# A change to a kernel

A Trainium2 kernel in Tile for eight cores. Each change is traced through the code before it is run; then its result is given, and at the end why.

## The reference

~~~python
import numpy as np
import jax
import jax.numpy as jnp
def _softmax(x, axis=-1):
    return jax.nn.softmax(x, axis=axis)
def _gelu(x):
    return jax.nn.gelu(x, approximate=True)
def _silu(x):
    return jax.nn.silu(x)
def _sigmoid(x):
    return jax.nn.sigmoid(x)
def _layernorm(x, axis=-1, eps=1e-05):
    m = jnp.mean(x, axis=axis, keepdims=True)
    v = jnp.var(x, axis=axis, keepdims=True)
    return (x - m) / jnp.sqrt(v + eps)
def _scatter_add(tgt, idx, src, axis=0):
    return tgt.at[idx].add(src)
def _segment_sum(src, seg, n):
    return jax.ops.segment_sum(src, seg, n)
kernel_name = 'mk_conv_preact_d1_conv_nchw384_r2_1af4f1'
def setup_float32(seed: int=0):
    np.random.seed(seed)
    _w = jnp.asarray
    def _rec_inputs():
        import jax
        import jax.numpy as jnp
        _gk = jax.random.key(0)
        x = -0.0003483 + 1 * jax.random.normal(jax.random.fold_in(_gk, 1), (16, 192, 48, 48), jnp.float32)
        return x
    x = _rec_inputs()
    def _L0_conv_setup():
        import jax, jax.numpy as jnp
        import numpy as np
        EPS = 1e-12
        key = jax.random.key(0)
        k1, k2, k3 = jax.random.split(key, 3)
        b, c, H, W = (16, 192, 48, 48)
        heads = 8
        x = jax.random.normal(k1, (b, c, H, W), dtype=jnp.float32)
        w_qkv = jax.random.normal(k2, (c, 3 * c), dtype=jnp.float32) / np.sqrt(c)
        temperature = jnp.ones((1, heads, 1, 1), dtype=jnp.float32)
        w_out = jax.random.normal(k3, (c, c), dtype=jnp.float32) / np.sqrt(c)
        b_out = jnp.zeros((c,), dtype=jnp.float32)
        return {'x': x, 'w_qkv': w_qkv, 'temperature': temperature, 'w_out': w_out, 'b_out': b_out}
    _L0_conv_all = _L0_conv_setup()
    _L0_conv_in = {k: v for k, v in _L0_conv_all.items() if k in ('w_qkv', 'temperature', 'w_out', 'b_out')}
    del _L0_conv_all
    return {'x': x, 'L0_conv_w_qkv': _L0_conv_in['w_qkv'], 'L0_conv_temperature': _L0_conv_in['temperature'], 'L0_conv_w_out': _L0_conv_in['w_out'], 'L0_conv_b_out': _L0_conv_in['b_out']}
def reference_float32(x, L0_conv_w_qkv, L0_conv_temperature, L0_conv_w_out, L0_conv_b_out):
    import jax
    import jax.numpy as jnp
    def _L0_conv_ref(x, w_qkv, temperature, w_out, b_out):
        import jax, jax.numpy as jnp
        import numpy as np
        EPS = 1e-12
        b, c, H, W = x.shape
        h = temperature.shape[1]
        d = c // h
        n = H * W
        xt = x.reshape(b, c, n).transpose(0, 2, 1)
        qkv = xt @ w_qkv
        q, k, v = jnp.split(qkv, 3, axis=-1)
        q = q.reshape(b, n, h, d).transpose(0, 2, 1, 3)
        k = k.reshape(b, n, h, d).transpose(0, 2, 3, 1)
        v = v.reshape(b, n, h, d).transpose(0, 2, 1, 3)
        q = q / jnp.maximum(jnp.sqrt(jnp.sum(q * q, axis=-2, keepdims=True)), EPS)
        k = k / jnp.maximum(jnp.sqrt(jnp.sum(k * k, axis=-1, keepdims=True)), EPS)
        k = k * temperature
        attn = jnp.einsum('bhpn,bhnq->bhpq', k, q)
        attn = jax.nn.softmax(attn, axis=-1)
        out = jnp.einsum('bhnp,bhpq->bhnq', v, attn)
        out = out.transpose(0, 2, 1, 3).reshape(b, n, c)
        out = out @ w_out + b_out
        out = out.transpose(0, 2, 1).reshape(b, c, H, W)
        return out
    def _gn(v, G=32, eps=1e-05):
        B_, C_, H_, W_ = v.shape
        g = v.reshape(B_, G, C_ // G, H_, W_)
        m = jnp.mean(g, axis=(2, 3, 4), keepdims=True)
        s = jnp.var(g, axis=(2, 3, 4), keepdims=True)
        return ((g - m) / jnp.sqrt(s + eps)).reshape(v.shape)
    def _ln_c(v, eps=1e-06):
        m = jnp.mean(v, axis=1, keepdims=True)
        s = jnp.var(v, axis=1, keepdims=True)
        return (v - m) / jnp.sqrt(s + eps)
    def _ln_t(v, eps=1e-05):
        m = jnp.mean(v, axis=-1, keepdims=True)
        s = jnp.var(v, axis=-1, keepdims=True)
        return (v - m) / jnp.sqrt(s + eps)
    def _to_tokens(v):
        B_, C_, H_, W_ = v.shape
        return v.reshape(B_, C_, H_ * W_).transpose(0, 2, 1)
    def _from_tokens(t, like):
        B_, C_, H_, W_ = like.shape
        return t.transpose(0, 2, 1).reshape(B_, C_, H_, W_)
    x = x + _L0_conv_ref(_gn(x), L0_conv_w_qkv, L0_conv_temperature, L0_conv_w_out, L0_conv_b_out)
    return x
_drawn_inputs = setup_float32
def setup_float32(seed=0):
    import zlib
    import numpy as np
    out = dict(_drawn_inputs(seed))
    spreads = {'L0_conv_temperature': (1.0, 0.2), 'L0_conv_b_out': (0.0, 0.1)}
    factors = {}
    for name, (base, spread) in spreads.items():
        noise = np.random.default_rng([zlib.crc32(name.encode()), seed]).standard_normal(out[name].shape)
        drawn = base * np.exp(spread * noise) if base else spread * noise
        out[name] = jnp.asarray(drawn.astype(out[name].dtype))
    for name, factor in factors.items():
        out[name] = (out[name] * factor).astype(out[name].dtype)
    return out
def setup_inputs():
    return {k: jnp.asarray(v).astype(jnp.bfloat16) for k, v in setup_float32(0).items()}
def reference(**inputs):
    out = reference_float32(**{k: v.astype(jnp.float32) for k, v in inputs.items()})
    return jax.tree.map(lambda v: v.astype(jnp.bfloat16), out)
~~~

## The kernel

This version passes the check below.

~~~python
import numpy as np
import ml_dtypes
from concourse import mybir
from concourse import bass
from concourse.libnrt import (
    PhysicalAddress,
    get_dma_mask_from_physical,
    logical_to_physical_core_id,
)
BF = mybir.dt.bfloat16
F32 = mybir.dt.float32
ALU = mybir.AluOpType
ACTF = mybir.ActivationFunctionType
ENG = mybir.EngineType
AX = mybir.AxisListType
PSUM = bass.MemoryType.PSUM
NB = 2
N = 2304
CH = 96
NBLK = N // 128
CUTS = [0, 256, 768, 1280, 1792, N]
PIECES = len(CUTS) - 1
LSC = 2.0**24
BIG = 2.0**46
ROWK = float(np.sqrt(1.0 / (72.0 * N)))
def input_shard_spec():
    return {"x": (("core_a", "core_b", "hbm"), None, None, None)}
def _senders(arm):
    base = arm.logical - arm.logical % 8
    dst = logical_to_physical_core_id(base, arm.node_id_4)
    masks = {}
    for r in range(1, 8):
        src = logical_to_physical_core_id(base + r, arm.node_id_4)
        masks[r] = get_dma_mask_from_physical(src, dst)
    pa = PhysicalAddress.from_phys(dst, node_id=arm.node_id_4)
    return masks, dict(pid=pa.pnc, routing_id=pa.rid)
def _constants(nc):
    ident = np.eye(CH, dtype=np.float32)
    grp = np.arange(CH) // 6
    same = (grp[:, None] == grp[None, :]).astype(np.float32)
    f32 = np.concatenate([ident, same / (6.0 * N)], axis=1)
    hsel = (np.arange(CH)[None, :] // 24 == np.arange(4)[:, None]).astype(np.float32)
    b16 = np.zeros((CH, 5 * CH), np.float32)
    b16[:, 0:CH] = same
    b16[:, CH : 2 * CH] = same - 12.0 * ident
    b16[0, 2 * CH : 3 * CH] = 1.0
    b16[1:5, 2 * CH : 3 * CH] = hsel
    for t in range(2):
        b16[0, (3 + t) * CH : (4 + t) * CH] = -BIG
        b16[1:5, (3 + t) * CH : (4 + t) * CH] = BIG * hsel
    bf = lambda a: np.ascontiguousarray(a).astype(ml_dtypes.bfloat16)
    return (
        nc.inline_tensor(bf(ident), name="tab_id"),
        nc.inline_tensor(np.ascontiguousarray(f32), name="tab_f32"),
        nc.inline_tensor(bf(b16), name="tab_b16"),
    )
def kernel(tc, ins, outs):
    nc = tc.nc
    x, wqkv, temp = ins["x"], ins["L0_conv_w_qkv"], ins["L0_conv_temperature"]
    wout, bout = ins["L0_conv_w_out"], ins["L0_conv_b_out"]
    xv = x.rearrange("b (t p) h w -> b p t (h w)", t=2)
    ov = outs[0].rearrange("b (t p) h w -> b p t (h w)", t=2)
    tab_i, tab_f, tab_b = _constants(nc)
    with (
        tc.sbuf_pool(name="cst", bufs=1) as cst,
        tc.sbuf_pool(name="big", bufs=1) as big,
        tc.sbuf_pool(name="wk", bufs=2) as wk,
        tc.tile_pool(name="ps", bufs=2, space=PSUM) as ps,
    ):
        recv = []
        for b in range(NB):
            for p in range(PIECES):
                w = CUTS[p + 1] - CUTS[p]
                recv.append([big.tile([CH, 2, w], BF, name=f"recv{b}_{p}_{r}") for r in range(7)])
        flat = [t for row in recv for t in row]
        nc.scalar.preload_act_table_set("natural_log_exp_and_others")
        xs = [big.tile([CH, 2, N], BF, name=f"x{b}") for b in range(NB)]
        for a, e in ((0, 256), (256, 512), (512, 1024), (1024, 1536), (1536, 2048), (2048, N)):
            nc.sync.dma_start(out=xs[0][:, :, a:e], in_=xv[0, :, :, a:e])
        identb = cst.tile([CH, CH], BF, name="identb")
        nc.scalar.dma_start(out=identb[:], in_=tab_i[:])
        tf = cst.tile([CH, 2 * CH], F32, name="tf")
        nc.sync.dma_start(out=tf[:], in_=tab_f[:])
        tb = cst.tile([CH, 5 * CH], BF, name="tb")
        nc.sync.dma_start(out=tb[:], in_=tab_b[:])
        wsb = cst.tile([CH, 2, 576], BF, name="wsb")
        nc.sync.dma_start(out=wsb[:], in_=wqkv.rearrange("(t p) j -> p t j", t=2))
        tmp = cst.tile([CH, 8], BF, name="tmp")
        bo = cst.tile([1, 192], BF, name="bo")
        with nc.allow_non_contiguous_dma(reason="eight values on every partition"):
            nc.gpsimd.dma_start(
                out=tmp[:], in_=temp.rearrange("a h c d -> a (h c d)").to_broadcast([CH, 8])
            )
        nc.gpsimd.dma_start(out=bo[:], in_=bout.rearrange("(a j) -> a j", a=1))
        wo = cst.tile([CH, 2, 192], BF, name="wo")
        nc.sync.dma_start(out=wo[:], in_=wout.rearrange("(t p) j -> p t j", t=2))
        for a, e in ((0, N // 2), (N // 2, N)):
            nc.sync.dma_start(out=xs[1][:, :, a:e], in_=xv[1, :, :, a:e])
        pid = nc.sync.partition_id()
        identf = tf[:, 0:CH]
        bd = tf[:, CH : 2 * CH]
        rowc = tb[:, 0 : 2 * CH].rearrange("p (k c) -> p k c", k=2)
        warm = cst.tile([128, 256], BF, name="warm")
        nc.vector.memset(warm[:], 0.0)
        xts = []
        for b in range(NB):
            xt = big.tile([128, NBLK, 193], BF, name=f"xt{b}")
            nc.vector.memset(xt[:, :, 192:193], 1.0)
            xts.append(xt)
        ones = cst.tile([CH, CH], BF, name="ones")
        nc.gpsimd.memset(ones[:], 1.0)
        epsc = cst.tile([CH, 3], F32, name="epsc")
        nc.gpsimd.memset(epsc[:, 0:1], 1e-5)
        nc.gpsimd.memset(epsc[:, 1:2], float(np.log(2.0) * 12))
        nc.gpsimd.memset(epsc[:, 2:3], 2.0**-63)
        res = [
            [big.tile([CH, 2, CUTS[p + 1] - CUTS[p]], BF, name=f"res{b}_{p}") for p in range(PIECES)]
            for b in range(NB)
        ]
        wvt = cst.tile([CH, 2, 192], BF, name="wvt")
        wkt = cst.tile([CH, 2, 192], BF, name="wkt")
        for i in range(2):
            nc.gpsimd.tensor_tensor(
                wkt[:, i].rearrange("p (h d) -> p h d", h=8),
                wsb[:, i, 192:384].rearrange("p (h d) -> p h d", h=8),
                tmp[:].rearrange("p (h a) -> p h a", a=1).to_broadcast([CH, 8, 24]),
                ALU.mult,
            )
        gt = [None, None]
        def gram_unit(b, k, m, eng):
            xt = xts[b]
            if k == 0:
                gt[b] = ps.tile([CH, 386], F32, name=f"g{b}", tag="g", bufs=2)
            g = gt[b]
            pt = ps.tile([128, 4, 2, CH], BF, name="pt", tag="py", bufs=2)
            def tr():
                for j in range(m):
                    for t in range(2):
                        nc.tensor.transpose(
                            pt[:, j, t, :],
                            xs[b][:, t, (k + j) * 128 : (k + j + 1) * 128],
                            identb[:],
                        )
            def ev():
                dst = xt[:, k : k + m, 0:192]
                src = pt[:, 0:m].rearrange("p m t c -> p m (t c)")
                if eng == "v":
                    nc.vector.tensor_copy(dst, src)
                else:
                    nc.scalar.copy(dst, src)
            def mm():
                for j in range(k, k + m):
                    sp = j == NBLK - 1
                    nc.tensor.matmul(
                        g[:, 0:193], lhsT=xt[:, j, 0:CH], rhs=xt[:, j], start=j == 0, stop=sp,
                        skip_group_check=True,
                    )
                    nc.tensor.matmul(
                        g[:, 289:386], lhsT=xt[:, j, CH:192], rhs=xt[:, j, CH:193],
                        start=False, stop=sp, skip_group_check=True,
                    )
            return tr, ev, mm
        def weights():
            pv = ps.tile([CH, 2, 2, CH], BF, name="pv", tag="t", bufs=2)
            for t in range(2):
                for ct in range(2):
                    nc.tensor.transpose(
                        pv[:, t, ct, :],
                        wsb[:, ct, 384 + CH * t : 384 + CH * (t + 1)],
                        identb[:],
                    )
            nc.scalar.copy(wvt[:].rearrange("p t (c k) -> p t c k", c=2), pv[:])
        def chain(b, fill):
            g = gt[b]
            sb = wk.tile([CH, 2], BF, name="sb")
            st = wk.tile([CH, 2, 2], F32, name="st")
            junk = wk.tile([CH, CH], BF, name="junk")
            raw = wk.tile([CH, CH], F32, name="raw")
            scol = g[:, 192:386].rearrange("p (t c) -> p t c", t=2)[:, :, 0:1]
            scol = bass_cols(g)
            nc.vector.tensor_copy(sb[:], scol)
            nc.scalar.copy(raw[:], g[:, CH:192])
            nc.vector.tensor_copy(st[:, 0, :], scol)
            for t in range(2):
                nc.vector.scalar_tensor_tensor(
                    junk[:], g[:, 289 * t : 289 * t + CH], 1.0, identf, ALU.mult, ALU.mult,
                    accum_out=st[:, 1, t : t + 1],
                )
            rp = ps.tile([1, 2, 2, CH], F32, name="rp", tag="sm", bufs=2)
            for t in range(2):
                nc.tensor.matmul(
                    rp[:, :, t, :], lhsT=sb[:, t : t + 1], rhs=rowc, start=True, stop=True,
                    skip_group_check=True,
                )
            nc.tensor.matmul(
                g[:, 193:289], lhsT=raw[:], rhs=identf, start=False, stop=False,
                skip_group_check=True,
            )
            so = ps.tile([CH, 2, 2], F32, name="so", tag="sm", bufs=2)
            nc.tensor.matmul(so[:], lhsT=bd, rhs=st[:], start=True, stop=True)
            rw = wk.tile([1, 2, 2, CH], BF, name="rw")
            nc.scalar.activation(rw[:], rp[:], ACTF.Copy, scale=ROWK)
            fill("v")
            dv = wk.tile([CH, 2], F32, name="dv")
            mv = wk.tile([CH, 2], F32, name="mv")
            nm = wk.tile([CH, 2], BF, name="nm")
            nc.vector.tensor_scalar(mv[:], so[:, 0, :], -1.0, None, ALU.mult)
            nc.vector.scalar_tensor_tensor(
                dv[:], mv[:], -1.0, mv[:], ALU.mult, ALU.mult
            )
            nc.vector.tensor_tensor(dv[:], dv[:], so[:, 1, :], ALU.add)
            nc.scalar.activation(dv[:], dv[:], ACTF.Ln, bias=epsc[:, 0:1])
            nc.scalar.activation(dv[:], dv[:], ACTF.Exp, scale=-0.5)
            nc.vector.tensor_copy(nm[:], mv[:])
            fill("v")
            for k in range(2):
                ra, rb = rw[:, k], rw[:, 1 - k]
                rbf = rb.rearrange("p t c -> p (t c)")
                nc.tensor.matmul(
                    g[:, 0:192], lhsT=ra[:, 0], rhs=rbf, start=False, stop=False,
                    skip_group_check=True,
                )
                nc.tensor.matmul(
                    g[:, 193:289], lhsT=ra[:, 1], rhs=rb[:, 0], start=False, stop=False,
                    skip_group_check=True,
                )
                nc.tensor.matmul(
                    g[:, 289:385], lhsT=ra[:, 1], rhs=rb[:, 1], start=False, stop=k == 1,
                    skip_group_check=True,
                )
            gs = wk.tile([CH, 2, 192], BF, name="gs")
            nc.vector.tensor_scalar(gs[:, 0], g[:, 0:192], dv[:, 0:1], None, ALU.mult)
            nc.scalar.mul(gs[:, 1], g[:, 193:385], dv[:, 1:2])
            fill("a")
            tq = wk.tile([CH, 2, 192], BF, name="tq")
            pr = wk.tile([CH, 2, 384], BF, name="pr")
            pts = []
            for i in range(2):
                pt = ps.tile([CH, 384], F32, name="ptt", tag="t", bufs=2)
                for j in range(2):
                    nc.tensor.matmul(
                        pt[:], lhsT=gs[:, j, CH * i : CH * (i + 1)], rhs=wsb[:, j, 0:384],
                        start=j == 0, stop=j == 1,
                    )
                pts.append(pt)
            sp = ps.tile([CH, 386], F32, name="sp", tag="sm", bufs=2)
            nc.tensor.matmul(
                sp[:, 0:192], lhsT=tb[0:5, 2 * CH : 3 * CH], rhs=tb[0:5, 3 * CH : 5 * CH],
                start=True, stop=False, skip_group_check=True,
            )
            for i in range(2):
                nc.scalar.mul(tq[:, i], pts[i][:, 0:192], dv[:, i : i + 1])
                nc.vector.scalar_tensor_tensor(
                    pr[:, i], pts[i][:], dv[:, i : i + 1], wsb[:, i, 0:384], ALU.mult, ALU.mult
                )
            fill("a")
            for i in range(2):
                for t in range(2):
                    nc.tensor.matmul(
                        sp[:, CH * t : CH * (t + 1)],
                        lhsT=wkt[:, i, CH * t : CH * (t + 1)],
                        rhs=tq[:, i, CH * t : CH * (t + 1)],
                        start=False, stop=False, skip_group_check=True,
                    )
            for i in range(2):
                nc.tensor.matmul(
                    sp[:, 192:384], lhsT=ones[:], rhs=pr[:, i, 0:192],
                    start=False, stop=False, skip_group_check=True,
                )
                for t in range(2):
                    nc.tensor.matmul(
                        sp[:, 384 + t : 385 + t],
                        lhsT=pr[:, i, 192 + CH * t : 192 + CH * (t + 1)], rhs=ones[:, 0:1],
                        start=False, stop=(i == 1 and t == 1), skip_group_check=True,
                    )
            fill("v")
            nr = wk.tile([CH, 194], F32, name="nr")
            nc.scalar.activation(nr[:], sp[:, 192:386], ACTF.Ln, scale=LSC, bias=epsc[:, 2:3])
            nc.scalar.activation(nr[:], nr[:], ACTF.Exp, scale=-0.5, bias=epsc[:, 1:2])
            rk = wk.tile([CH, 2], F32, name="rk")
            nrk = wk.tile([CH, 2], F32, name="nrk")
            lo = wk.tile([CH, 2, CH], F32, name="lo")
            lj = wk.tile([CH, 2, CH], F32, name="lj")
            ng = wk.tile([CH, 2], F32, name="ng")
            ex = wk.tile([CH, 2, CH], BF, name="ex")
            sm = wk.tile([CH, 2], F32, name="smx")
            aa = wk.tile([CH, 2, CH], BF, name="aa")
            nc.vector.tensor_scalar(nrk[:], nr[:, 192:194], 1e12, -1.0, ALU.min, ALU.mult)
            nc.vector.scalar_tensor_tensor(
                lo[:].rearrange("p t c -> p (t c)"), nr[:, 0:192], 1e12, sp[:, 0:192],
                ALU.min, ALU.mult,
            )
            nc.vector.tensor_scalar(rk[:], nr[:, 192:194], 1e12, None, ALU.min)
            fill("a")
            for t in range(2):
                nc.vector.tensor_scalar(
                    lj[:, t], lo[:, t], nrk[:, t : t + 1], None, ALU.mult, ALU.min,
                    accum_out=ng[:, t : t + 1],
                )
                nc.scalar.activation(
                    ex[:, t], lo[:, t], ACTF.Exp, scale=rk[:, t : t + 1],
                    bias=ng[:, t : t + 1], accum_out=sm[:, t : t + 1],
                )
            for t in range(2):
                nc.vector.reciprocal(sm[:, t : t + 1], sm[:, t : t + 1])
                nc.vector.tensor_scalar(aa[:, t], ex[:, t], sm[:, t : t + 1], None, ALU.mult)
            fill("v")
            cp = ps.tile([CH, 2, 192], F32, name="cp", tag="sm", bufs=2)
            for t in range(2):
                nc.tensor.matmul(
                    cp[:, t], lhsT=aa[:, t], rhs=wvt[:, t], start=True, stop=True,
                    skip_group_check=True,
                )
            ct = wk.tile([CH, 2, 192], BF, name="ct")
            nc.scalar.copy(ct[:, 0], cp[:, 0])
            nc.vector.tensor_copy(ct[:, 1], cp[:, 1])
            fill("a")
            ms = wk.tile([CH, 2, 192], BF, name="ms")
            mp = ps.tile([CH, 2, 192], F32, name="mp", tag="t", bufs=2)
            for i in range(2):
                for t in range(2):
                    nc.tensor.matmul(
                        mp[:, i], lhsT=ct[:, t, CH * i : CH * (i + 1)], rhs=wo[:, t],
                        start=t == 0, stop=t == 1, skip_group_check=True,
                    )
            nc.vector.tensor_scalar(ms[:, 0], mp[:, 0], dv[:, 0:1], None, ALU.mult)
            nc.scalar.mul(ms[:, 1], mp[:, 1], dv[:, 1:2])
            fill("v")
            bp = ps.tile([CH, 2], F32, name="bp", tag="sm", bufs=2)
            for t in range(2):
                nc.tensor.matmul(
                    bp[:, t : t + 1], lhsT=bo[:, CH * t : CH * (t + 1)], rhs=ones[0:1, 0:1],
                    start=True, stop=False, skip_group_check=True,
                )
                for i in range(2):
                    nc.tensor.matmul(
                        bp[:, t : t + 1], lhsT=ms[:, i, CH * t : CH * (t + 1)],
                        rhs=nm[:, i : i + 1], start=False, stop=i == 1, skip_group_check=True,
                    )
            bias = wk.tile([CH, 2], F32, name="bias")
            nc.vector.tensor_copy(bias[:], bp[:])
            outp[b] = (ms, bias)
        def bass_cols(g):
            return g[:, 192:386:193]
        outp = [None, None]
        def apply(b, p):
            ms, bias = outp[b]
            rt = res[b][p]
            lo, hi = CUTS[p], CUTS[p + 1]
            w = hi - lo
            ys = []
            for t in range(2):
                y = ps.tile([CH, 512], F32, name="y", tag="py", bufs=2)
                for i in range(2):
                    nc.tensor.matmul(
                        y[:, 0:w], lhsT=ms[:, i, CH * t : CH * (t + 1)], rhs=xs[b][:, i, lo:hi],
                        start=i == 0, stop=(i == 1 and t == 0),
                    )
                if t:
                    nc.tensor.matmul(
                        y[:, 0:w], lhsT=identb[:], rhs=xs[b][:, t, lo:hi], start=False, stop=True,
                    )
                ys.append(y)
            nc.vector.scalar_tensor_tensor(
                rt[:, 0], ys[0][:, 0:w], bias[:, 0:1], xs[b][:, 0, lo:hi], ALU.add, ALU.add
            )
            nc.scalar.activation(rt[:, 1], ys[1][:, 0:w], ACTF.Identity, bias=bias[:, 1:2])
        def send(cc, b, p):
            s = b * PIECES + p
            for arm in tc.SwitchCoreId([ENG.Pool], n=256):
                masks, to = _senders(arm)
                r = arm.logical % 8
                if r:
                    far = masks[r] != 0xFFFF
                    cc.remote_dma(
                        recv[s][r - 1][:], res[b][p][:], remote_sem=cc.sems[2 * s + far],
                        dma_engine_mask=masks[r], **to,
                    )
                else:
                    if s == 0:
                        cc.wait_entry_barrier(synchronizes=[])
                    for far in range(2):
                        rs = [q for q in masks if (masks[q] != 0xFFFF) == bool(far)]
                        cc.wait_inc(
                            cc.sems[2 * s + far],
                            sum(bin(masks[q]).count("1") for q in rs),
                            acquire=[recv[s][q - 1][:] for q in rs],
                        )
        def store(b, p, rs):
            s = b * PIECES + p
            lo, hi = CUTS[p], CUTS[p + 1]
            for r in rs:
                src = recv[s][r - 1] if r else res[b][p]
                nc.sync.dma_start(out=ov[2 * r + b, :, :, lo:hi], in_=src[:], cond=(pid == 0))
        with tc.collective(
            replica_groups=[list(range(8))], shared_outs=[t[:] for t in flat],
            sems=2 * NB * PIECES,
        ) as cc:
            with tc.manual_schedule(engines={ENG.PE, ENG.DVE, ENG.Activation}):
                wp = ps.tile([128, 256], F32, name="wp", tag="t", bufs=2)
                for _ in range(8):
                    nc.tensor.matmul(wp[:], lhsT=warm[:, 0:128], rhs=warm[:], start=True, stop=True)
                k, prev = 0, None
                for m in (2, 2, 4, 4, 4, 2):
                    tr, ev, mm = gram_unit(0, k, m, "v")
                    tr()
                    ev()
                    if prev:
                        prev()
                    prev = mm
                    k += m
                prev()
                weights()
                units = [gram_unit(1, 2 * u, 2, "v") for u in range(0)]
                state = dict(u=0, prev=None)
                def fill0(eng):
                    if state["prev"]:
                        state["prev"]()
                        state["prev"] = None
                    if state["u"] < NBLK // 2:
                        tr, ev, mm = gram_unit(1, 2 * state["u"], 2, eng)
                        tr()
                        ev()
                        state["prev"] = mm
                        state["u"] += 1
                chain(0, fill0)
                todo = list(range(PIECES))
                def piece(b):
                    p = todo.pop(0)
                    apply(b, p)
                    send(cc, b, p)
                    store(b, p, range(8))
                piece(0)
                piece(0)
                while state["prev"] or state["u"] < NBLK // 2:
                    fill0("a")
                cnt = [0]
                def fill1(eng):
                    cnt[0] += 1
                    if todo and cnt[0] % 2 == 0:
                        piece(0)
                chain(1, fill1)
                while todo:
                    piece(0)
                todo = list(range(PIECES))
                while todo:
                    piece(1)
~~~

## The check

Each version is built for the chip and then run in the instruction-level simulator with its race detector on. The run must end, and the outputs must be finite and agree with the reference within bounds. A version can fail by a data race, a semaphore race, a deadlock, NaN or inf, wrong values, a read of memory that it has not written, or a refusal by the build. The simulator fills memory that was never written with NaN and refuses most reads of bytes that still belong to an earlier tile. Tile gives a tile its slot at its first write; tiles of one tag take their slots in the order in which the code first writes them, while other ready work may be reordered; a deadlock over slots is found when the kernel is built. The race detector takes semaphore waits and drains, with what follows from them, as order. Queue order serves between TensorE's matmuls and transposes, except in the row-tile case below; on another engine it does not order a compute instruction's write after an earlier compute instruction's read, whatever the distance. It also counts as data races, when nothing orders them, two engines on one PSUM bank and 32-partition quadrant, reads included; two matmuls from different row tiles of one tiling mode into one bank and quadrant; and two Pool instructions in which different Q7 cores both read or both write the same 16 partitions, the cores being counted from each operand's start partition. A wait on an engine's compute instruction covers its earlier compute instructions. Most reads of SBUF or PSUM bytes last written under another tensor's name are refused, padding included.

## Change 1, to the kernel above

~~~diff
--- before.py
+++ after.py
@@ -20,6 +20,7 @@
 NBLK = N // 128
 CUTS = [0, 256, 768, 1280, 1792, N]
 PIECES = len(CUTS) - 1
+GROUPS = ((1, 2, 3), (4, 5, 6, 7))
 LSC = 2.0**24
 BIG = 2.0**46
 ROWK = float(np.sqrt(1.0 / (72.0 * N)))
@@ -59,7 +60,7 @@
     x, wqkv, temp = ins["x"], ins["L0_conv_w_qkv"], ins["L0_conv_temperature"]
     wout, bout = ins["L0_conv_w_out"], ins["L0_conv_b_out"]
     xv = x.rearrange("b (t p) h w -> b p t (h w)", t=2)
-    ov = outs[0].rearrange("b (t p) h w -> b p t (h w)", t=2)
+    ov = outs[0].rearrange("(r b) (t p) h w -> b p r t (h w)", b=NB, t=2)
     tab_i, tab_f, tab_b = _constants(nc)
     with (
         tc.sbuf_pool(name="cst", bufs=1) as cst,
@@ -71,7 +72,7 @@
         for b in range(NB):
             for p in range(PIECES):
                 w = CUTS[p + 1] - CUTS[p]
-                recv.append([big.tile([CH, 2, w], BF, name=f"recv{b}_{p}_{r}") for r in range(7)])
+                recv.append([big.tile([CH, len(g), 2, w], BF, name=f"recv{b}_{p}_{g[0]}") for g in GROUPS])
         flat = [t for row in recv for t in row]
         nc.scalar.preload_act_table_set("natural_log_exp_and_others")
         xs = [big.tile([CH, 2, N], BF, name=f"x{b}") for b in range(NB)]
@@ -126,158 +127,174 @@
                 tmp[:].rearrange("p (h a) -> p h a", a=1).to_broadcast([CH, 8, 24]),
                 ALU.mult,
             )
-        gt = [None, None]
-        def gram_unit(b, k, m, eng):
-            xt = xts[b]
-            if k == 0:
-                gt[b] = ps.tile([CH, 386], F32, name=f"g{b}", tag="g", bufs=2)
-            g = gt[b]
-            pt = ps.tile([128, 4, 2, CH], BF, name="pt", tag="py", bufs=2)
-            def tr():
-                for j in range(m):
+        ga, gb = [None, None], [None, None]
+        class Unit:
+            def __init__(self, b, k, m):
+                self.b, self.k, self.m = b, k, m
+            def tr(self):
+                self.pt = ps.tile([128, 2, 2, CH], BF, name="pt", tag="py", bufs=2)
+                for j in range(self.m):
                     for t in range(2):
                         nc.tensor.transpose(
-                            pt[:, j, t, :],
-                            xs[b][:, t, (k + j) * 128 : (k + j + 1) * 128],
+                            self.pt[:, j, t, :],
+                            xs[self.b][:, t, (self.k + j) * 128 : (self.k + j + 1) * 128],
                             identb[:],
                         )
-            def ev():
-                dst = xt[:, k : k + m, 0:192]
-                src = pt[:, 0:m].rearrange("p m t c -> p m (t c)")
+            def ev(self, eng):
+                dst = xts[self.b][:, self.k : self.k + self.m, 0:192]
+                src = self.pt[:, 0 : self.m].rearrange("p m t c -> p m (t c)")
                 if eng == "v":
                     nc.vector.tensor_copy(dst, src)
                 else:
                     nc.scalar.copy(dst, src)
-            def mm():
-                for j in range(k, k + m):
+            def mm(self):
+                b, xt = self.b, xts[self.b]
+                if self.k == 0:
+                    ga[b] = ps.tile([CH, 193], F32, name="ga", tag="ga", bufs=1)
+                    gb[b] = ps.tile([CH, 193], F32, name="gb", tag="gb", bufs=1)
+                for j in range(self.k, self.k + self.m):
                     sp = j == NBLK - 1
                     nc.tensor.matmul(
-                        g[:, 0:193], lhsT=xt[:, j, 0:CH], rhs=xt[:, j], start=j == 0, stop=sp,
+                        ga[b][:], lhsT=xt[:, j, 0:CH], rhs=xt[:, j], start=j == 0, stop=sp,
                         skip_group_check=True,
                     )
                     nc.tensor.matmul(
-                        g[:, 289:386], lhsT=xt[:, j, CH:192], rhs=xt[:, j, CH:193],
-                        start=False, stop=sp, skip_group_check=True,
-                    )
-            return tr, ev, mm
-        def weights():
-            pv = ps.tile([CH, 2, 2, CH], BF, name="pv", tag="t", bufs=2)
+                        gb[b][:, CH:193], lhsT=xt[:, j, CH:192], rhs=xt[:, j, CH:193],
+                        start=j == 0, stop=sp, skip_group_check=True,
+                    )
+        units = [[Unit(b, 2 * u, 2) for u in range(NBLK // 2)] for b in range(NB)]
+        def dummy(k, w=128):
+            for _ in range(k):
+                nc.tensor.matmul(
+                    wp[:, 0:w], lhsT=warm[:, 0:128], rhs=warm[:, 0:w], start=True, stop=True
+                )
+        def pv_tr():
+            pv[0] = ps.tile([CH, 2, 2, CH], BF, name="pv", tag="py", bufs=2)
             for t in range(2):
                 for ct in range(2):
                     nc.tensor.transpose(
-                        pv[:, t, ct, :],
+                        pv[0][:, t, ct, :],
                         wsb[:, ct, 384 + CH * t : 384 + CH * (t + 1)],
                         identb[:],
                     )
-            nc.scalar.copy(wvt[:].rearrange("p t (c k) -> p t c k", c=2), pv[:])
-        def chain(b, fill):
-            g = gt[b]
+        def pv_ev():
+            nc.vector.tensor_copy(wvt[:].rearrange("p t (c k) -> p t c k", c=2), pv[0][:])
+        pv = [None]
+        def chain(b, at):
+            a, bb = ga[b], gb[b]
             sb = wk.tile([CH, 2], BF, name="sb")
             st = wk.tile([CH, 2, 2], F32, name="st")
             junk = wk.tile([CH, CH], BF, name="junk")
             raw = wk.tile([CH, CH], F32, name="raw")
-            scol = g[:, 192:386].rearrange("p (t c) -> p t c", t=2)[:, :, 0:1]
-            scol = bass_cols(g)
-            nc.vector.tensor_copy(sb[:], scol)
-            nc.scalar.copy(raw[:], g[:, CH:192])
-            nc.vector.tensor_copy(st[:, 0, :], scol)
-            for t in range(2):
-                nc.vector.scalar_tensor_tensor(
-                    junk[:], g[:, 289 * t : 289 * t + CH], 1.0, identf, ALU.mult, ALU.mult,
-                    accum_out=st[:, 1, t : t + 1],
-                )
+            nc.scalar.copy(raw[:], a[:, CH:192])
+            nc.scalar.copy(sb[:, 0:1], a[:, 192:193])
+            nc.vector.tensor_copy(st[:, 0, 1:2], bb[:, 192:193])
+            nc.vector.scalar_tensor_tensor(
+                junk[:], bb[:, CH:192], 1.0, identf, ALU.mult, ALU.mult, accum_out=st[:, 1, 1:2]
+            )
+            nc.scalar.copy(sb[:, 1:2], bb[:, 192:193])
+            nc.vector.tensor_copy(st[:, 0, 0:1], a[:, 192:193])
+            nc.vector.scalar_tensor_tensor(
+                junk[:], a[:, 0:CH], 1.0, identf, ALU.mult, ALU.mult, accum_out=st[:, 1, 0:1]
+            )
+            at("stats")
+            nc.tensor.matmul(
+                bb[:, 0:CH], lhsT=raw[:], rhs=identf, start=False, stop=False,
+                skip_group_check=True,
+            )
             rp = ps.tile([1, 2, 2, CH], F32, name="rp", tag="sm", bufs=2)
             for t in range(2):
                 nc.tensor.matmul(
                     rp[:, :, t, :], lhsT=sb[:, t : t + 1], rhs=rowc, start=True, stop=True,
                     skip_group_check=True,
                 )
-            nc.tensor.matmul(
-                g[:, 193:289], lhsT=raw[:], rhs=identf, start=False, stop=False,
-                skip_group_check=True,
-            )
             so = ps.tile([CH, 2, 2], F32, name="so", tag="sm", bufs=2)
             nc.tensor.matmul(so[:], lhsT=bd, rhs=st[:], start=True, stop=True)
             rw = wk.tile([1, 2, 2, CH], BF, name="rw")
             nc.scalar.activation(rw[:], rp[:], ACTF.Copy, scale=ROWK)
-            fill("v")
+            at("so")
             dv = wk.tile([CH, 2], F32, name="dv")
-            mv = wk.tile([CH, 2], F32, name="mv")
+            mq = wk.tile([CH, 2], F32, name="mq")
             nm = wk.tile([CH, 2], BF, name="nm")
-            nc.vector.tensor_scalar(mv[:], so[:, 0, :], -1.0, None, ALU.mult)
-            nc.vector.scalar_tensor_tensor(
-                dv[:], mv[:], -1.0, mv[:], ALU.mult, ALU.mult
-            )
-            nc.vector.tensor_tensor(dv[:], dv[:], so[:, 1, :], ALU.add)
-            nc.scalar.activation(dv[:], dv[:], ACTF.Ln, bias=epsc[:, 0:1])
+            for t in range(2):
+                nc.vector.tensor_scalar(
+                    mq[:, t : t + 1], so[:, 0, t : t + 1], so[:, 0, t : t + 1],
+                    so[:, 1, t : t + 1], ALU.mult, ALU.subtract,
+                )
+            nc.vector.tensor_scalar(nm[:], so[:, 0, :], -1.0, None, ALU.mult)
+            nc.scalar.activation(dv[:], mq[:], ACTF.Ln, scale=-1.0, bias=epsc[:, 0:1])
             nc.scalar.activation(dv[:], dv[:], ACTF.Exp, scale=-0.5)
-            nc.vector.tensor_copy(nm[:], mv[:])
-            fill("v")
+            at("var")
             for k in range(2):
                 ra, rb = rw[:, k], rw[:, 1 - k]
-                rbf = rb.rearrange("p t c -> p (t c)")
-                nc.tensor.matmul(
-                    g[:, 0:192], lhsT=ra[:, 0], rhs=rbf, start=False, stop=False,
-                    skip_group_check=True,
-                )
-                nc.tensor.matmul(
-                    g[:, 193:289], lhsT=ra[:, 1], rhs=rb[:, 0], start=False, stop=False,
-                    skip_group_check=True,
-                )
-                nc.tensor.matmul(
-                    g[:, 289:385], lhsT=ra[:, 1], rhs=rb[:, 1], start=False, stop=k == 1,
-                    skip_group_check=True,
+                nc.tensor.matmul(
+                    a[:, 0:192], lhsT=ra[:, 0], rhs=rb.rearrange("p t c -> p (t c)"),
+                    start=False, stop=k == 1, skip_group_check=True,
+                )
+                nc.tensor.matmul(
+                    bb[:, 0:192], lhsT=ra[:, 1], rhs=rb.rearrange("p t c -> p (t c)"),
+                    start=False, stop=k == 1, skip_group_check=True,
                 )
             gs = wk.tile([CH, 2, 192], BF, name="gs")
-            nc.vector.tensor_scalar(gs[:, 0], g[:, 0:192], dv[:, 0:1], None, ALU.mult)
-            nc.scalar.mul(gs[:, 1], g[:, 193:385], dv[:, 1:2])
-            fill("a")
-            tq = wk.tile([CH, 2, 192], BF, name="tq")
-            pr = wk.tile([CH, 2, 384], BF, name="pr")
-            pts = []
-            for i in range(2):
-                pt = ps.tile([CH, 384], F32, name="ptt", tag="t", bufs=2)
-                for j in range(2):
-                    nc.tensor.matmul(
-                        pt[:], lhsT=gs[:, j, CH * i : CH * (i + 1)], rhs=wsb[:, j, 0:384],
-                        start=j == 0, stop=j == 1,
-                    )
-                pts.append(pt)
+            nc.vector.tensor_scalar(gs[:, 0], a[:, 0:192], dv[:, 0:1], None, ALU.mult)
+            nc.scalar.mul(gs[:, 1], bb[:, 0:192], dv[:, 1:2])
+            dw = wk.tile([CH, 2, 384], BF, name="dw")
+            dk = wk.tile([CH, 2, 192], BF, name="dk")
+            for i in (1, 0):
+                nc.vector.tensor_scalar(
+                    dw[:, i], wsb[:, i, 0:384], dv[:, i : i + 1], None, ALU.mult
+                )
+                nc.scalar.mul(dk[:, i], wkt[:, i], dv[:, i : i + 1])
+            at("gs")
+            tk = ps.tile([CH, 2, 192], F32, name="tk", tag="t", bufs=2)
+            tp = ps.tile([CH, 2, 192], F32, name="tp", tag="t", bufs=2)
+            for dst, c in ((tk, 192), (tp, 0)):
+                for i in range(2):
+                    for j in range(2):
+                        nc.tensor.matmul(
+                            dst[:, i], lhsT=gs[:, j, CH * i : CH * (i + 1)],
+                            rhs=wsb[:, j, c : c + 192], start=j == 0, stop=j == 1,
+                            skip_group_check=True,
+                        )
             sp = ps.tile([CH, 386], F32, name="sp", tag="sm", bufs=2)
             nc.tensor.matmul(
                 sp[:, 0:192], lhsT=tb[0:5, 2 * CH : 3 * CH], rhs=tb[0:5, 3 * CH : 5 * CH],
                 start=True, stop=False, skip_group_check=True,
             )
-            for i in range(2):
-                nc.scalar.mul(tq[:, i], pts[i][:, 0:192], dv[:, i : i + 1])
-                nc.vector.scalar_tensor_tensor(
-                    pr[:, i], pts[i][:], dv[:, i : i + 1], wsb[:, i, 0:384], ALU.mult, ALU.mult
-                )
-            fill("a")
+            at("T")
+            tq = wk.tile([CH, 2, 192], BF, name="tq")
+            prk = wk.tile([CH, 2, 192], BF, name="prk")
+            prq = wk.tile([CH, 2, 192], BF, name="prq")
+            for i in range(2):
+                nc.vector.tensor_tensor(prk[:, i], tk[:, i], dw[:, i, 192:384], ALU.mult)
+            for i in range(2):
+                nc.scalar.copy(tq[:, i], tp[:, i])
+                nc.vector.tensor_tensor(prq[:, i], tq[:, i], dw[:, i, 0:192], ALU.mult)
+            at("pr")
             for i in range(2):
                 for t in range(2):
                     nc.tensor.matmul(
+                        sp[:, 384 + t : 385 + t],
+                        lhsT=prk[:, i, CH * t : CH * (t + 1)], rhs=ones[:, 0:1],
+                        start=False, stop=False, skip_group_check=True,
+                    )
+            for i in range(2):
+                for t in range(2):
+                    nc.tensor.matmul(
                         sp[:, CH * t : CH * (t + 1)],
-                        lhsT=wkt[:, i, CH * t : CH * (t + 1)],
+                        lhsT=dk[:, i, CH * t : CH * (t + 1)],
                         rhs=tq[:, i, CH * t : CH * (t + 1)],
                         start=False, stop=False, skip_group_check=True,
                     )
             for i in range(2):
                 nc.tensor.matmul(
-                    sp[:, 192:384], lhsT=ones[:], rhs=pr[:, i, 0:192],
-                    start=False, stop=False, skip_group_check=True,
-                )
-                for t in range(2):
-                    nc.tensor.matmul(
-                        sp[:, 384 + t : 385 + t],
-                        lhsT=pr[:, i, 192 + CH * t : 192 + CH * (t + 1)], rhs=ones[:, 0:1],
-                        start=False, stop=(i == 1 and t == 1), skip_group_check=True,
-                    )
-            fill("v")
+                    sp[:, 192:384], lhsT=ones[:], rhs=prq[:, i],
+                    start=False, stop=i == 1, skip_group_check=True,
+                )
+            at("norm")
             nr = wk.tile([CH, 194], F32, name="nr")
             nc.scalar.activation(nr[:], sp[:, 192:386], ACTF.Ln, scale=LSC, bias=epsc[:, 2:3])
             nc.scalar.activation(nr[:], nr[:], ACTF.Exp, scale=-0.5, bias=epsc[:, 1:2])
-            rk = wk.tile([CH, 2], F32, name="rk")
             nrk = wk.tile([CH, 2], F32, name="nrk")
             lo = wk.tile([CH, 2, CH], F32, name="lo")
             lj = wk.tile([CH, 2, CH], F32, name="lj")
@@ -285,26 +302,26 @@
             ex = wk.tile([CH, 2, CH], BF, name="ex")
             sm = wk.tile([CH, 2], F32, name="smx")
             aa = wk.tile([CH, 2, CH], BF, name="aa")
-            nc.vector.tensor_scalar(nrk[:], nr[:, 192:194], 1e12, -1.0, ALU.min, ALU.mult)
+            at("rn")
             nc.vector.scalar_tensor_tensor(
                 lo[:].rearrange("p t c -> p (t c)"), nr[:, 0:192], 1e12, sp[:, 0:192],
                 ALU.min, ALU.mult,
             )
-            nc.vector.tensor_scalar(rk[:], nr[:, 192:194], 1e12, None, ALU.min)
-            fill("a")
+            nc.vector.tensor_scalar(nrk[:], nr[:, 192:194], 1e12, -1.0, ALU.min, ALU.mult)
             for t in range(2):
                 nc.vector.tensor_scalar(
                     lj[:, t], lo[:, t], nrk[:, t : t + 1], None, ALU.mult, ALU.min,
                     accum_out=ng[:, t : t + 1],
                 )
                 nc.scalar.activation(
-                    ex[:, t], lo[:, t], ACTF.Exp, scale=rk[:, t : t + 1],
+                    ex[:, t], lj[:, t], ACTF.Exp, scale=-1.0,
                     bias=ng[:, t : t + 1], accum_out=sm[:, t : t + 1],
                 )
+            at("exp")
             for t in range(2):
                 nc.vector.reciprocal(sm[:, t : t + 1], sm[:, t : t + 1])
                 nc.vector.tensor_scalar(aa[:, t], ex[:, t], sm[:, t : t + 1], None, ALU.mult)
-            fill("v")
+            at("aa")
             cp = ps.tile([CH, 2, 192], F32, name="cp", tag="sm", bufs=2)
             for t in range(2):
                 nc.tensor.matmul(
@@ -312,27 +329,28 @@
                     skip_group_check=True,
                 )
             ct = wk.tile([CH, 2, 192], BF, name="ct")
-            nc.scalar.copy(ct[:, 0], cp[:, 0])
-            nc.vector.tensor_copy(ct[:, 1], cp[:, 1])
-            fill("a")
+            for t in range(2):
+                nc.scalar.copy(ct[:, t], cp[:, t])
+            at("ct")
             ms = wk.tile([CH, 2, 192], BF, name="ms")
-            mp = ps.tile([CH, 2, 192], F32, name="mp", tag="t", bufs=2)
-            for i in range(2):
-                for t in range(2):
-                    nc.tensor.matmul(
-                        mp[:, i], lhsT=ct[:, t, CH * i : CH * (i + 1)], rhs=wo[:, t],
+            mps = [ps.tile([CH, 192], F32, name="mp", tag="t", bufs=2) for _ in range(2)]
+            for t in range(2):
+                for i in range(2):
+                    nc.tensor.matmul(
+                        mps[i][:], lhsT=ct[:, t, CH * i : CH * (i + 1)], rhs=wo[:, t],
                         start=t == 0, stop=t == 1, skip_group_check=True,
                     )
-            nc.vector.tensor_scalar(ms[:, 0], mp[:, 0], dv[:, 0:1], None, ALU.mult)
-            nc.scalar.mul(ms[:, 1], mp[:, 1], dv[:, 1:2])
-            fill("v")
+            at("mp")
+            nc.vector.tensor_scalar(ms[:, 0], mps[0][:], dv[:, 0:1], None, ALU.mult)
+            nc.scalar.mul(ms[:, 1], mps[1][:], dv[:, 1:2])
             bp = ps.tile([CH, 2], F32, name="bp", tag="sm", bufs=2)
             for t in range(2):
                 nc.tensor.matmul(
                     bp[:, t : t + 1], lhsT=bo[:, CH * t : CH * (t + 1)], rhs=ones[0:1, 0:1],
                     start=True, stop=False, skip_group_check=True,
                 )
-                for i in range(2):
+            for i in range(2):
+                for t in range(2):
                     nc.tensor.matmul(
                         bp[:, t : t + 1], lhsT=ms[:, i, CH * t : CH * (t + 1)],
                         rhs=nm[:, i : i + 1], start=False, stop=i == 1, skip_group_check=True,
@@ -340,8 +358,6 @@
             bias = wk.tile([CH, 2], F32, name="bias")
             nc.vector.tensor_copy(bias[:], bp[:])
             outp[b] = (ms, bias)
-        def bass_cols(g):
-            return g[:, 192:386:193]
         outp = [None, None]
         def apply(b, p):
             ms, bias = outp[b]
@@ -365,83 +381,89 @@
                 rt[:, 0], ys[0][:, 0:w], bias[:, 0:1], xs[b][:, 0, lo:hi], ALU.add, ALU.add
             )
             nc.scalar.activation(rt[:, 1], ys[1][:, 0:w], ACTF.Identity, bias=bias[:, 1:2])
-        def send(cc, b, p):
+        def send(b, p):
             s = b * PIECES + p
             for arm in tc.SwitchCoreId([ENG.Pool], n=256):
                 masks, to = _senders(arm)
                 r = arm.logical % 8
                 if r:
-                    far = masks[r] != 0xFFFF
+                    g = int(r in GROUPS[1])
                     cc.remote_dma(
-                        recv[s][r - 1][:], res[b][p][:], remote_sem=cc.sems[2 * s + far],
-                        dma_engine_mask=masks[r], **to,
-                    )
-                else:
-                    if s == 0:
-                        cc.wait_entry_barrier(synchronizes=[])
-                    for far in range(2):
-                        rs = [q for q in masks if (masks[q] != 0xFFFF) == bool(far)]
-                        cc.wait_inc(
-                            cc.sems[2 * s + far],
-                            sum(bin(masks[q]).count("1") for q in rs),
-                            acquire=[recv[s][q - 1][:] for q in rs],
-                        )
-        def store(b, p, rs):
+                        recv[s][g][:, r - GROUPS[g][0]], res[b][p][:],
+                        remote_sem=cc.sems[2 * s + g], dma_engine_mask=masks[r], **to,
+                    )
+                elif s == 0:
+                    cc.wait_entry_barrier(synchronizes=[])
+        def collect(b, p, g):
             s = b * PIECES + p
+            for arm in tc.SwitchCoreId([ENG.Pool], n=256):
+                masks, to = _senders(arm)
+                if arm.logical % 8 == 0:
+                    cc.wait_inc(
+                        cc.sems[2 * s + g], sum(bin(masks[q]).count("1") for q in GROUPS[g]),
+                        acquire=[recv[s][g][:]],
+                    )
             lo, hi = CUTS[p], CUTS[p + 1]
-            for r in rs:
-                src = recv[s][r - 1] if r else res[b][p]
-                nc.sync.dma_start(out=ov[2 * r + b, :, :, lo:hi], in_=src[:], cond=(pid == 0))
+            for t in range(2):
+                nc.sync.dma_start(
+                    out=ov[b][:, GROUPS[g][0] : GROUPS[g][-1] + 1, t, lo:hi],
+                    in_=recv[s][g][:, :, t, :], cond=(pid == 0),
+                )
+        def own(b, p):
+            lo, hi = CUTS[p], CUTS[p + 1]
+            nc.sync.dma_start(out=ov[b][:, 0, :, lo:hi], in_=res[b][p][:], cond=(pid == 0))
+        def piece(b, p):
+            apply(b, p)
+            send(b, p)
+        U = units[1]
+        hooks0 = {
+            "stats": lambda: (U[0].tr(), dummy(2)),
+            "so": lambda: (U[1].tr(), dummy(4), U[0].ev("a")),
+            "var": lambda: U[1].ev("v"),
+            "gs": lambda: (dummy(6), U[2].tr()),
+            "T": lambda: (U[0].mm(),),
+            "pr": lambda: U[2].ev("a"),
+            "norm": lambda: (U[1].mm(), U[3].tr(), U[2].mm(), U[4].tr(), U[3].ev("v")),
+            "rn": lambda: (U[4].ev("a"), U[3].mm(), pv_tr(), pv_ev()),
+            "exp": lambda: (U[5].tr(), U[4].mm(), U[6].tr(), U[5].ev("v"), U[5].mm()),
+            "aa": lambda: U[6].ev("v"),
+            "ct": lambda: (U[7].tr(), U[6].mm(), U[7].ev("v"), U[8].tr(), U[8].ev("a")),
+            "mp": lambda: U[7].mm(),
+        }
+        hooks1 = {
+            "stats": lambda: piece(0, 2),
+            "var": lambda: None,
+            "T": lambda: piece(0, 3),
+            "rn": lambda: piece(0, 4),
+        }
         with tc.collective(
             replica_groups=[list(range(8))], shared_outs=[t[:] for t in flat],
             sems=2 * NB * PIECES,
         ) as cc:
-            with tc.manual_schedule(engines={ENG.PE, ENG.DVE, ENG.Activation}):
+            with tc.manual_schedule(engines={ENG.PE, ENG.DVE, ENG.Activation, ENG.Pool, ENG.SP}):
                 wp = ps.tile([128, 256], F32, name="wp", tag="t", bufs=2)
-                for _ in range(8):
-                    nc.tensor.matmul(wp[:], lhsT=warm[:, 0:128], rhs=warm[:], start=True, stop=True)
-                k, prev = 0, None
-                for m in (2, 2, 4, 4, 4, 2):
-                    tr, ev, mm = gram_unit(0, k, m, "v")
-                    tr()
-                    ev()
+                dummy(10, 256)
+                prev = None
+                for u in units[0]:
+                    u.tr()
+                    u.ev("v")
                     if prev:
-                        prev()
-                    prev = mm
-                    k += m
-                prev()
-                weights()
-                units = [gram_unit(1, 2 * u, 2, "v") for u in range(0)]
-                state = dict(u=0, prev=None)
-                def fill0(eng):
-                    if state["prev"]:
-                        state["prev"]()
-                        state["prev"] = None
-                    if state["u"] < NBLK // 2:
-                        tr, ev, mm = gram_unit(1, 2 * state["u"], 2, eng)
-                        tr()
-                        ev()
-                        state["prev"] = mm
-                        state["u"] += 1
-                chain(0, fill0)
-                todo = list(range(PIECES))
-                def piece(b):
-                    p = todo.pop(0)
-                    apply(b, p)
-                    send(cc, b, p)
-                    store(b, p, range(8))
-                piece(0)
-                piece(0)
-                while state["prev"] or state["u"] < NBLK // 2:
-                    fill0("a")
-                cnt = [0]
-                def fill1(eng):
-                    cnt[0] += 1
-                    if todo and cnt[0] % 2 == 0:
-                        piece(0)
-                chain(1, fill1)
-                while todo:
-                    piece(0)
-                todo = list(range(PIECES))
-                while todo:
-                    piece(1)
+                        prev.mm()
+                    prev = u
+                prev.mm()
+                chain(0, lambda k: hooks0.get(k, lambda: None)())
+                piece(0, 0)
+                piece(0, 1)
+                U[8].mm()
+                chain(1, lambda k: hooks1.get(k, lambda: None)())
+                for p in range(PIECES):
+                    piece(1, p)
+                for b, seq in (
+                    (0, "O0 O1 N0 O2 N1 O3 F0 N2 O4 N3 F1 N4 F2 F3 F4"),
+                    (1, "O0 N0 O1 N1 F0 O2 N2 F1 O3 N3 F2 O4 N4 F3 F4"),
+                ):
+                    for k, p in ((e[0], int(e[1])) for e in seq.split()):
+                        if k == "O":
+                            own(b, p)
+                        else:
+                            collect(b, p, int(k == "F"))
~~~

### Trace

1. Hunks in order.
   - `GROUPS`; `ov` becomes `b p r t (h w)`; `recv` becomes two tiles per piece, `[CH, 3 or 4, 2, w]`.
   - The Gram splits into `ga` and `gb` (one slot each); `Unit` objects rotate tag `py`; `dummy` rewrites `wp` (tag `t`).
   - `chain`: statistics reordered, `mq` replaces `mv`, new `dw`, `dk`, `prk`, `prq`, `tk`, `tp`; `rk` is gone and `lj` becomes an operand.
   - `mp` becomes two tiles; the loops that fill `bp` are reordered.
   - `send`, `collect` and `own` replace `send` and `store`; semaphores go by group; Pool and SP join the manual schedule.

2. PSUM space. `ga` 1, `gb` 1, `py` 2, `t` 2, `sm` 2: eight banks, as many as exist. The largest tile is `sp`, 386 fp32 (1544 B), inside 2 KiB.

3. SBUF in bytes, padded to 32 B.
   - `big`: `recv` 14 × 9216 = 129024, `xs` 18432, `xt` 2 × 6976 = 13952, `res` 18432; together 179840.
   - `cst`: 7680.
   - `wk`, one set: 11648 with `dw` 1536 and `dk`, `tq`, `prk`, `prq` 768 each; doubled, 23296.
   - Total 210816 against about 208 KiB. It fits by about 2,000 B on the printed tiles.

4. Does `gb` read columns that nothing wrote? `gb[b][:, CH:193]` starts at j = 0, which clears the bank's bits. `bb[:, 0:CH]` is first written by the `raw` transpose with `start=False`; those bits are clear, so it overwrites. The rank-one matmuls then add over 0:192. `gs[:, 1]` reads bytes that are all written.

5. One slot for `ga`: can batch 1 overwrite batch 0? `U[0].mm()` runs in hook "T", after both `gs` reads of `a` and `bb`. Tile makes the new first write wait for that release, and the reads come earlier in program order, so no cycle arises.

6. `py` by hand, batch 1. U0.tr and U1.tr take two slots; U2.tr ("gs") needs U0.ev ("so"); U3.tr needs U1.ev ("var"); U4.tr needs U2.ev ("pr"); `pv` needs U3.ev ("norm"); U5.tr needs U4.ev ("rn"); U6.tr needs `pv_ev`; U7.tr needs U5.ev; U8.tr needs U6.ev ("aa"). `piece(0, 0)` needs U7.ev and U8.ev ("ct"). Every release is written earlier. Each `mm` follows its `ev`, and the order U0 to U8 holds.

7. Tag `t`: `wp` is last written by `dummy(6)` in hook "gs"; `tk` takes the free slot and `tp` the slot of `wp` afterwards. `tp` is fully written before `nc.scalar.copy(tq[:, i], tp[:, i])`. The two `mp` tiles then replace `tk` and `tp`. No deadlock.

8. Variance: `mq` = mean·mean − E2, with two fp32 pointer scalars in PSUM. The Trainium skill's PSUM page limits tensor inputs from PSUM to one and does not count pointer scalars. `Ln(-mq + eps)` gives the earlier variance.

9. Logits: earlier `tq` carried `dv`; now `dk` does. `prk` and `prq` use `dw`, also `dv`-scaled, so products agree. `sp` has one `start=True` matmul, and every later column finds its bit clear first and then set. In `tk` the i = 0 group is finished before i = 1 starts.

10. Softmax: `nrk` is −rk, so `lj` is the negated logit and `ng` the minimum of it. `Exp(-lj + ng)` is exp(logit − max). The element output of an op with an accumulator remains the product. Masked columns give zero.

11. `bp`: the new order is
    `bp[:, t : t + 1], lhsT=bo[...]`, `start=True` for t = 0 and t = 1, then `for i`, `for t` with `start=False`. By hand:
    - t = 0: clears the bank's bits, writes b_out[0:96] to column 0, sets its bit.
    - t = 1: `start=True` again in the same tile and the same partitions. The Trainium skill's PSUM page says that such a matmul clears the bits over the whole 2 KiB bank on the quadrants written, data kept. Column 0's bit goes to clear; column 1 is set.
    - i = 0, t = 0: `start=False` on column 0 with the bit clear: it overwrites. b_out[0:96] is lost.
    - i = 0, t = 1: column 1's bit is set, so it adds.
    - i = 1: both add.
    In the old order each column's three matmuls finished before the next start. Does a check refuse it? `skip_group_check=True` stands on all of them.

12. Size of the error: `bias[:, 0:1]` feeds `rt[:, 0]` of every pixel. `L0_conv_b_out` is drawn with spread 0.1, so 96 of 192 channels shift by about 0.1 in outputs of order 1, some 7% in the root mean square, on every core and both batches. The values remain finite, and bf16 rounding is far smaller.

13. Collective: group g waits for the sum of `bin(masks[q]).count("1")` over its own senders, and each sender of that group uses `cc.sems[2 * s + g]`; only all arrivals reach it. Core 0 passes its entry barrier at s = 0, and the senders never wait for `collect`, so no cycle is seen.

14. Stores: `ov[b][:, 1:4, t, lo:hi]` is [96, 3, w], like `recv[s][0][:, :, t, :]`; 4:8 gives four. `(r b)` maps to 2r + b as before.

15. Weighing: space, slots, bits elsewhere and semaphores hold on the printed lines. The second `start=True` in `bp` drops half of b_out on every schedule, since TensorE writes land in issue order. The forecast is finite wrong values; only a very loose bound would let it through.

Verdict before the run: it gives wrong values (chance of passing: 5 in 100).

### Result

The version gave wrong values.

~~~text
AssertionError: relative error 6.391585e-02 > 2e-2
assert 0.06391585160172093 < 0.02
~~~

## Trying a fix

Step 11 of the trace found this fault. The message's relative error 6.391585e-02 against 2e-2 fits step 12's estimate of some 7%: the second `start=True` in `bp` costs column 0 its `bo` term. The repair has to leave one bit-clearing matmul in that bank, the first one issued, so `start=t == 0` suffices and the new loop order stays.

~~~diff
--- before.py
+++ after.py
@@ -348,5 +348,5 @@
                 nc.tensor.matmul(
                     bp[:, t : t + 1], lhsT=bo[:, CH * t : CH * (t + 1)], rhs=ones[0:1, 0:1],
-                    start=True, stop=False, skip_group_check=True,
+                    start=t == 0, stop=False, skip_group_check=True,
                 )
             for i in range(2):
~~~

With `start=t == 0` the first matmul clears the bank's bits and sets column 0; the second finds column 1 clear and overwrites it. All four later matmuls then find set bits and add. No tile, slot or count changes. The risk left is a smaller numerical fault or a race that the comparison hid; the error's size agrees with the lost bias alone, so a pass is likely. Chance of passing: 92 in 100.

The patched version passed the check.

The run confirms that one start in `bp` is enough; the patched version was not run on a chip. The patch cures the fault and gives up nothing of the change. The try's "has to leave one bit-clearing matmul in that bank" is too strict. The kernel before the change had two starts there and passed, since each column's sum was finished first. Putting the `ms` matmuls back inside the `for t` loop would be another place to mend.

## Why change 1 failed

The rule comes from the Trainium skill's PSUM page: a start clears the has-written bits of the whole 2 KiB bank on the quadrants it writes and keeps the data, and a later matmul without a start overwrites where the bit is clear. The kernel before the change ran all three matmuls of one column before the next start, so no open sum was cleared. A chip would be harmed too, silently: the page measured this on trn2.

The trace in hindsight. The trace's forecast was right, and step 11 decided it by following the bits of both `bp` columns.

Step 2 is false in one place: "The largest tile is `sp`, 386 fp32 (1544 B)". The largest is `y`, `[CH, 512]` F32, 2048 B, exactly one bank; the count of eight banks stands.

Step 3's total was recounted: 179840 + 7680 + 23296 = 210816, which leaves about 2,000 B.

The patched version keeps the rest of the change, so the doubts closed in steps 4 to 10, 13 and 14 are settled for the simulator: the single `ga` and `gb` slots, the `py` and `t` rotation, the new softmax form, the group semaphores and the stores.

To carry over. When loops of accumulating matmuls are reordered, list every start in the bank and check that no group sharing its quadrants is still open when the next start is issued; disjoint columns do not protect it.
